# A change to a kernel

A Trainium2 kernel in raw Bass. Each change is traced through the code before it is run; then its result is given, and at the end why.

## The inputs

From the reference program:

~~~python
kernel_name = 'mk_gnn_preln_d1_gnn_r32_a22cc9'
_drawn_inputs = setup_inputs
def setup_inputs(seed: int=0):
    np.random.seed(seed)
    _w = jnp.asarray
    def _rec_inputs():
        import jax
        import jax.numpy as jnp
        _gk = jax.random.key(seed)
        x = -0.000202 + 1 * jax.random.normal(jax.random.fold_in(_gk, 1), (50000, 128), jnp.float32)
        src = jax.random.randint(jax.random.fold_in(_gk, 2), (25000,), 0, 50000, jnp.int32)
        dst = jnp.minimum((50000 * jax.random.uniform(jax.random.fold_in(_gk, 3), (25000,)) ** 2.0).astype(jnp.int32), 49999)
        _o = jnp.argsort(dst, stable=True)
        src = src[_o]
        dst = dst[_o]
        edge_weight = jax.random.uniform(jax.random.fold_in(_gk, 12), (25000,), jnp.float32, 0.0, 0.999998)
        return (x, src, dst, edge_weight)
    x, src, dst, edge_weight = _rec_inputs()
    def _L0_gnn_setup():
        import jax, jax.numpy as jnp
        import numpy as np
        N, E, H = (50000, 25000, 128)
        LN_EPS = 1e-05
        def layer_norm(x, gamma, beta):
            mu = jnp.mean(x, axis=-1, keepdims=True)
            var = jnp.mean((x - mu) ** 2, axis=-1, keepdims=True)
            return (x - mu) * jax.lax.rsqrt(var + LN_EPS) * gamma + beta
        key = jax.random.key(seed)
        ks = jax.random.split(key, 8)
        sc = 1.0 / np.sqrt(2 * H)
        return {'x': jax.random.normal(ks[0], (N, H), dtype=jnp.float32), 'edge_index': jax.random.randint(ks[1], (2, E), 0, N, dtype=jnp.int64), 'edge_weights': jax.random.uniform(ks[2], (E,), dtype=jnp.float32), 'msg_w': jax.random.normal(ks[3], (2 * H, H), dtype=jnp.float32) * sc, 'msg_b': jnp.zeros((H,), jnp.float32), 'msg_g': jnp.ones((H,), jnp.float32), 'msg_beta': jnp.zeros((H,), jnp.float32), 'upd_w': jax.random.normal(ks[4], (2 * H, H), dtype=jnp.float32) * sc, 'upd_b': jnp.zeros((H,), jnp.float32), 'upd_g': jnp.ones((H,), jnp.float32), 'upd_beta': jnp.zeros((H,), jnp.float32), 'gate_w': jax.random.normal(ks[5], (H, 1), dtype=jnp.float32) / np.sqrt(H), 'gate_b': jnp.zeros((1,), jnp.float32)}
    _L0_gnn_all = _L0_gnn_setup()
    _L0_gnn_in = {k: v for k, v in _L0_gnn_all.items() if k in ('msg_w', 'msg_b', 'msg_g', 'msg_beta', 'upd_w', 'upd_b', 'upd_g', 'upd_beta', 'gate_w', 'gate_b')}
    del _L0_gnn_all
    return {'x': x, 'src': src, 'dst': dst, 'edge_weight': edge_weight, 'L0_gnn_msg_w': _L0_gnn_in['msg_w'], 'L0_gnn_msg_b': _L0_gnn_in['msg_b'], 'L0_gnn_msg_g': _L0_gnn_in['msg_g'], 'L0_gnn_msg_beta': _L0_gnn_in['msg_beta'], 'L0_gnn_upd_w': _L0_gnn_in['upd_w'], 'L0_gnn_upd_b': _L0_gnn_in['upd_b'], 'L0_gnn_upd_g': _L0_gnn_in['upd_g'], 'L0_gnn_upd_beta': _L0_gnn_in['upd_beta'], 'L0_gnn_gate_w': _L0_gnn_in['gate_w'], 'L0_gnn_gate_b': _L0_gnn_in['gate_b']}
def setup_inputs(seed=0):
    import zlib
    import numpy as np
    out = dict(_drawn_inputs(seed))
    spreads = {'L0_gnn_msg_b': (0.0, 0.659),
     'L0_gnn_msg_g': (1.0, 0.6),
     'L0_gnn_msg_beta': (0.0, 0.8),
     'L0_gnn_upd_b': (0.0, 0.1),
     'L0_gnn_upd_g': (1.0, 0.2),
     'L0_gnn_upd_beta': (0.0, 0.276)}
    factors = {}
    for name, (base, spread) in spreads.items():
        noise = np.random.default_rng([zlib.crc32(name.encode()), seed]).standard_normal(out[name].shape)
        drawn = base * np.exp(spread * noise) if base else spread * noise
        out[name] = jnp.asarray(drawn.astype(out[name].dtype))
    for name, factor in factors.items():
        out[name] = (out[name] * factor).astype(out[name].dtype)
    return out
~~~

## The kernel

This version passes the check below. Parts that the changes do not touch are left out, as marked.

~~~python
from contextlib import ExitStack
import concourse.bass as bass
from concourse import mybir
N, E, H = 50000, 25000, 128
P = 128
G = 4
NG = -(-N // (P * G))
LAST_BASE = N - P * G
J = 196
EG = J // G
EPAD = P * J
FULL = E // J
REST = E - FULL * J
RING = 30
EPS = 1e-5
FAR = float(1 << 20)
NO_NODE = 1 << 17
XS = 8
BORDERS1, VIOLATIONS, FLAG, BORDERS2, MATRICES, INDICES, WEIGHTS = 3, 7, 8, 10, 14, 26, 34
f32, bf16, i32 = mybir.dt.float32, mybir.dt.bfloat16, mybir.dt.int32
u32, u8 = mybir.dt.uint32, mybir.dt.uint8
ALU, ACT, AX = mybir.AluOpType, mybir.ActivationFunctionType, mybir.AxisListType
class Group:
    def __init__(self, at, turn=None, un=0):
        self.at, self.turn, self.un = at, turn, un
    def back(self, k):
        return Group(self.at - k, self.turn, self.un)
    def times(self, c, d=0):
        return c * self.at + d if self.turn is None else self.turn * (c * self.un) + (c * self.at + d)
    def rounds(self, c, d=0, ring=4):
        a = c * (self.at // ring) + d
        return a if self.turn is None else self.turn * (c * self.un // ring) + a
class Steps:
    def __init__(self, sem, per):
        self.sem, self.per, self.eng, self.g, self.n = sem, per, None, None, 0
    def begin(self, eng, g):
        self.eng, self.g, self.n = eng, g, 0
    def mark(self, ins):
        self.n += 1
        assert self.n <= self.per
        ins.then_inc(self.sem, 1)
    def wait(self):
        self.eng.wait_ge(self.sem, self.g.times(self.per, self.n))
    def after(self, eng, g, n=None):
        eng.wait_ge(self.sem, g.times(self.per, self.per if n is None else n))
def run_steps(eng, step, n_groups, skew, lead, un):
    turns = (n_groups - 1 - lead) // un
    stop = lead + turns * un
    for s in range(lead):
        step(Group(s))
    with eng.Fori(0, turns) as i:
        for u in range(un):
            step(Group(lead + u, i, un))
    for s in range(stop, n_groups + skew):
        step(Group(s))
def live(g, n_groups):
    return g.turn is not None or 0 <= g.at < n_groups
def beyond(g, n):
    return g.turn is not None or g.at >= n
def build(nc, x, src, dst, edge_weight, msg_w, msg_b, msg_g, msg_beta, upd_w, upd_b, upd_g, upd_beta,
# ... lines 61 to 63 left out
    with ctx:
        def sb(name, shape, dt=f32):
            return ctx.enter_context(nc.sbuf_tensor(name, shape, dt))
        def sem(name):
            return ctx.enter_context(nc.semaphore(name))
        def sem4(name):
            return [sem(f"{name}{i}") for i in range(4)]
        sums_dram = nc.dram_tensor("running_sums", (EPAD, H), f32).ap()
        sorted_dram = nc.dram_tensor("sorted_edges", (EPAD, 4), i32).ap()
        ring = sb("ring", [P, RING * 2 * G * H])
        work = sb("work", [P, 14 * G * H])
        o = work[:, 0:4 * G * H].rearrange("p (a k h) -> p a k h", a=4, h=H)
        t_buf = work[:, 4 * G * H:8 * G * H].rearrange("p (a k h) -> p a k h", a=4, h=H)
        ht_dst = work[:, 8 * G * H:12 * G * H].rearrange("p (a f) -> p a f", a=4)
        ht_src = work[:, 12 * G * H:14 * G * H].rearrange("p (a f) -> p a f", a=2)
        hrow = sb("hrow", [P, 4, G, H])
        acc = sb("acc", [P, 4, G, H])
        at_ = sb("at", [P, 2, G * H])
        xload = sb("xload", [P, XS, G, H])
        junk = sb("junk", [P, 2, G, H], bf16)
        w_all = sb("w_all", [P, 4, H])
        w_u1 = sb("w_u1", [P, H + 1])
        w_ug = sb("w_ug", [P, H])
        g_msg = sb("g_msg", [P, H])
        be_msg = sb("be_msg", [P, H])
        g_upd = sb("g_upd", [P, H])
        be_upd = sb("be_upd", [P, H])
        ident = sb("ident", [P, P])
        ones = hrow[:, 0, 0, :]
        below = hrow[:, 0, 1, :]
        above = hrow[:, 0, 2, :]
        bias = hrow[0:1, 1:4, :, :].rearrange("p a b h -> p (a b h)")[:, 0:3 * (3 * H + 1)].rearrange(
            "p (c h) -> p c h", c=3)
        bias_sum = sb("bias_sum", [1, 2])
        bias_b = sb("bias_b", [1, 3, 3 * H + 1], bf16)
        bias3 = sb("bias3", [3, 3 * H + 1], bf16)
        ones3 = sb("ones3", [3, P], bf16)
        wmean = sb("wmean", [P, 4])
        st = sb("st", [P, 4, 2 * G, 6])
# ... lines 103 to 122 left out
        def pre(i, n=J):
            return prep[:, i * (J + 4):i * (J + 4) + n]
# ... lines 125 to 131 left out
        TAIL_SLOT = EG - RING
        tail_x, tail_h, tail_f, tail_a, tail_o = (
            ring[:, (TAIL_SLOT * 2 * G + k) * H:(TAIL_SLOT * 2 * G + k + 1) * H] for k in range(5))
# ... lines 135 to 141 left out
        pt = ctx.enter_context(nc.psum_tensor("pt", [P, 2, G * H], f32))
        pm = ctx.enter_context(nc.psum_tensor("pm", [P, G, H], f32))
        pa = ctx.enter_context(nc.psum_tensor("pa", [P, G * H], f32))
        py = ctx.enter_context(nc.psum_tensor("py", [P, 2, G, 2 * H], f32))
# ... lines 146 to 166 left out
        def stages(kind, names):
            return {n: Steps(sem(f"{kind}_{n}"), per) for n, per in names.items()}
# ... lines 169 to 183 left out
        nd = stages("node", common)
        tl = stages("tail", common)
        tl.update(stages("tail", {"msg": 1, "sum": 1, "aflip": 1, "at": 1}))
        ed = stages("edge", {**common, "h": 2, "ht": 1,
# ... lines 188 to 193 left out
                             "aflip": 1})
        def rows4(v):
            return v.rearrange("p (k h) -> p k h", h=H)
        def yg(g):
            return pm if g.at % 2 == 0 else rows4(pa[:, :])
        def slot(g, part, base=None, n=G):
            if g.turn is None:
                a = (g.at % RING) * 2 * G * H + part * G * H
                return rows4(ring[:, a:a + n * H])
            return rows4(ring[:, bass.ds(base + part * G * H, n * H)])
        def slot_base(eng, g):
            return None if g.turn is None else eng.snap((g.times(1) % RING) * (2 * G * H))
        def column(t, c, k):
            return t[:, c + k:c + k + 1] if isinstance(c, int) else t[:, bass.ds(c + k, 1)]
        def one_mark(L, eng, g, ins):
            L.begin(eng, g)
            L.mark(ins)
        def row_stats(L, g, rows, at):
            for m in range(rows.shape[1]):
                last = nc.vector.bn_stats(st[:, g.at % 4, at + m, :], rows[:, m, :])
            return last
        def aggregate(L, g, n):
            for m in range(n):
                last = nc.vector.bn_aggr(mv[:, (g.at + 1) % 4, m, :], st[:, g.at % 4, m, :])
            L.mark(last)
        def logs(act, d, s, k):
            one_mark(d["ln"], act, s, nc.scalar.activation(lnv[:, s.at % 4, 0:k], mv[:, s.at % 4, 0:k, 1], ACT.Ln,
                                                           bias=eps_col[:, :]))
        def rstds(act, d, s, k):
            act.wait_ge(d["ln"].sem, s.times(1, 1))
            one_mark(d["rstd"], act, s, nc.scalar.activation(rs[:, s.at % 4, 0:k], lnv[:, s.at % 4, 0:k], ACT.Exp,
                                                             scale=-0.5))
        def minus_mean(dve, d, g, n):
            d["rstd"].after(dve, g.back(-1))
            s4 = (g.at + 1) % 4
            one_mark(d["nb"], dve, g, nc.vector.scalar_tensor_tensor(
                nb[:, s4, 0:n], mv[:, s4, 0:n, 0], -1.0, rs[:, s4, 0:n], ALU.mult, ALU.mult))
        def h_rows(g, dest, rows, at):
            s4 = (g.at + 1) % 4
            for m in range(rows.shape[1]):
                last = nc.scalar.activation(dest[:, m, :], rows[:, m, :], ACT.Relu, bias=nb[:, s4, at + m:at + m + 1],
                                            scale=rs[:, s4, at + m:at + m + 1])
            return last
        def squares(prod, slot, at, n=G, j=0):
            for k in range(n):
                last = nc.scalar.activation(junk[:, j, k, :], prod[:, k, 0:H], ACT.Square, scale=float(H) ** -0.5,
                                            accum_out=mv[:, slot, at + k, 1:2])
            return last
        def post(act, d, g, slot, at, n=G):
            d["upd"].after(act, g)
            squares(py[:, g.at % 2], slot, at, n)
            one_mark(d["post"], act, g, nc.scalar.activation(ge[:, g.at % 2, 0:n], py[:, g.at % 2, 0:n, H], ACT.Exp,
                                                             scale=-1.0))
        def gated_relu(act, d, g, n=G):
            d["beta"].after(act, g)
            for k in range(n):
                last = nc.scalar.activation(t_buf[:, g.at % 4, k, :], t_buf[:, g.at % 4, k, :], ACT.Relu,
                                            scale=gt[:, g.at % 4, k:k + 1])
            one_mark(d["relu"], act, g, last)
        def gain(dve, d, g, which, n=G):
            L, b = d["gain"], g.at % 4
            if which == 0:
                d["post"].after(dve, g)
                L.begin(dve, g)
                L.mark(nc.vector.tensor_scalar(e1[:, b, 0:n], ge[:, g.at % 2, 0:n], 1.0, None, ALU.add))
            elif which == 1:
                L.wait()
                L.mark(nc.vector.reciprocal(gt[:, b, 0:n], e1[:, b, 0:n]))
            else:
                L.wait()
                L.mark(nc.vector.tensor_scalar(omg[:, b, 0:n], gt[:, b, 0:n], -1.0, 1.0, ALU.mult, ALU.add))
        def mix_row(g, k, h, xr, dest):
            return nc.vector.scalar_tensor_tensor(dest[:, k, :], h[:, k, :], omg[:, g.at % 4, k:k + 1], xr[:, k, :],
                                                  ALU.mult, ALU.add)
        def over_rows(v, n=G):
            return v[:, :].unsqueeze(1).to_broadcast([P, n, H])
        def by_std(t, prod, g, slot, at, second, op, n=G):
            for k in range(n):
                last = nc.vector.scalar_tensor_tensor(t[:, k, :], prod[:, k, 0:H], rs[:, slot, at + k:at + k + 1],
                                                      second[:, :], ALU.mult, op)
            return last
        def beta(dve, d, g, t, by, n=G, name="beta", after="gamma"):
            d[after].after(dve, g)
            one_mark(d[name], dve, g, nc.vector.tensor_tensor(t, t, over_rows(by, n), ALU.add))
        def final(pool, d, g, dest, n=G):
            d["relu"].after(pool, g)
            one_mark(d["final"], pool, g, nc.gpsimd.tensor_tensor(dest, dest, t_buf[:, g.at % 4, 0:n, :], ALU.add))
        block = ctx.enter_context(nc.Block())
        @block.sync
        def _(sp):
            sp.wait_ge(s_memset, 1)
            for dest, a in ((src_i, src), (dst_i, dst), (w_f, edge_weight)):
                sp.dma_start(dest[0:FULL, :], a[0:FULL * J].rearrange("(p j) -> p j", j=J)).then_inc(s_e, 16)
                sp.dma_start(dest[FULL:FULL + 1, 0:REST], a[FULL * J:E].rearrange("(p j) -> p j", p=1)).then_inc(s_e, 16)
            sp.dma_start(w_all[:, 0:2, :], msg_w.rearrange("(a p) h -> p a h", p=P)).then_inc(s_w, 16)
            sp.dma_start(w_all[:, 2:4, :], upd_w.rearrange("(a p) h -> p a h", p=P)).then_inc(s_w, 16)
            sp.dma_start(w_u1[:, H:H + 1], gate_w).then_inc(s_w, 16)
            sp.dma_start(bias[0:1, 0, 0:H], msg_b.rearrange("(a h) -> a h", a=1)).then_inc(s_w, 16)
            sp.dma_start(bias[0:1, 0, H:2 * H], upd_b.rearrange("(a h) -> a h", a=1)).then_inc(s_w, 16)
            sp.dma_start(bias[0:1, 0, 2 * H:2 * H + 1], gate_b.rearrange("(a h) -> a h", a=1)).then_inc(s_w, 16)
            for dest, a in ((g_msg, msg_g), (be_msg, msg_beta), (g_upd, upd_g), (be_upd, upd_beta)):
                sp.dma_start(dest[:, :], a.partition_broadcast(P)).then_inc(s_w, 16)
            sp.wait_ge(s_bsplit, 1)
            sp.dma_start(bias3[:, :], bias_b[0:1, :, :]).then_inc(s_b3, 16)
            def base(g):
                return LAST_BASE if g.turn is None and g.at == NG - 1 else g.times(P * G)
            def rows(t, g):
                b = base(g)
                v = t[b:b + P * G, :] if g.turn is None else t[bass.ds(b, P * G), :]
                return v.rearrange("(p k) h -> p k h", k=G)
            def node_step(s):
                if live(s, NG):
                    if beyond(s, XS):
                        nd["mix"].after(sp, s.back(XS))
                    sp.dma_start(xload[:, s.at % XS], rows(x, s)).then_inc(s_x[s.at % XS], 16)
                g = s.back(XS)
                if live(g, NG):
                    nd["final"].after(sp, g)
                    if g.turn is None and g.at == NG - 1:
                        q = g.back(1)
                        sp.wait_ge(s_st[q.at % 4], q.rounds(16, 16))
                    sp.dma_start(rows(out, g), o[:, g.at % 4]).then_inc(s_st[g.at % 4], 16)
            run_steps(sp, node_step, NG, XS, 9, 8)
            sums_v = sums_dram.rearrange("(p j) h -> p j h", j=J)
            def edge_step(g):
                ed["sum"].after(sp, g)
                c = g.times(G)
                v = sums_v[:, c:c + G, :] if g.turn is None else sums_v[:, bass.ds(c, G), :]
                sp.dma_start(v, acc[:, g.at % 4]).then_inc(s_sums[g.at % 4], 16)
            run_steps(sp, edge_step, EG, 0, 9, 4)
            for i in range(4):
                sp.wait_ge(s_st[i], 16 * len(range(i, NG, 4)))
                sp.wait_ge(s_sums[i], 16 * len(range(i, EG, 4)))
                sp.wait_ge(s_scat[i], 16 * G * len(range(i, EG, 4)))
            sp.wait_ge(s_to, 16)
        @block.gpsimd
        def _(pool):
            nc.gpsimd.memset(ones[:, :], 1.0)
            nc.gpsimd.memset(eps_col[:, :], EPS)
            nc.gpsimd.memset(ones3[:, :], 1.0)
            nc.gpsimd.iota(tidx[:, 2:3], [[0, 1]], base=0, channel_multiplier=J).then_inc(s_const, 1)
            pool.wait_ge(s_const, 1)
            nc.gpsimd.affine_select(out=ident[:, :], in_=ones[:, :], compare_op=ALU.is_equal, fill=0.0, base=0,
# ... lines 337 to 339 left out
            nc.gpsimd.affine_select(out=above[:, :], in_=ones[:, :], compare_op=ALU.is_gt, fill=0.0, base=0,
                                    pattern=[[-1, P]], channel_multiplier=1).then_inc(s_const, 1)
            pool.wait_ge(s_prep, FLAG)
            unordered = pool.value_load(flag_i[0:1, 0:1], min_val=0, max_val=1)
            with pool.If(unordered > 0):
# ... lines 345 to 347 left out
                with pool.Fori(0, J) as t:
                    nc.gpsimd.tensor_copy(stage_r[:, :], rank_i[:, bass.ds(t, 1)])
                    nc.gpsimd.tensor_copy(stage_e[:, :], rec[:, bass.ds(t * 4, 4)]).then_inc(s_stage, 1)
                    pool.wait_ge(s_stage, t + 1)
                    pool.reg_alu(last_row, last_row, EPAD - 1, ALU.min)
# ... lines 353 to 359 left out
            with pool.Else():
                pool.nop()
            pool.wait_ge(s_prep, INDICES)
            if_tail = dict(bounds_check=N - 1, oob_is_err=False)
            def gather(dest, rows, idx, s):
                pool.indirect_dma_start(out=dest, out_offset=None, in_=rows,
                                        in_offset=bass.IndirectOffsetOnAxis(ap=idx, axis=0),
                                        **(if_tail if rows is x else {})).then_inc(s, 16)
            def scatter(rows, idx, s):
                pool.indirect_dma_start(out=out, out_offset=bass.IndirectOffsetOnAxis(ap=idx, axis=0),
                                        in_=rows, in_offset=None, **if_tail).then_inc(s, 16)
            def gather_row(g, n):
                if n == 0 and g >= 4:
                    pool.wait_ge(s_gath[g % 4], 2 * G * 16 * (g // 4))
                c = g * G + n % G
                gather(slot(Group(g), n // G)[:, n % G, :], x, (gidx if n >= G else src_i)[:, c:c + 1], s_gath[g % 4])
            def gather_group(g):
                for n in range(2 * G):
                    gather_row(g, n)
            done = 0
            for g in range(NG):
                upto = min(RING * 2 * G, (g + 4) * RING * 2 * G // NG)
                for n in range(done, upto):
                    gather_row(n // (2 * G), n % (2 * G))
                done = upto
                final(pool, nd, Group(g), o[:, g % 4])
            for i in range(4):
                pool.wait_ge(s_st[i], 16 * len(range(i, NG, 4)))
            for g in range(EG):
                final(pool, ed, Group(g), o[:, g % 4])
                pool.wait_ge(ed["final"].sem, g + 1)
                for k in range(G):
                    c = g * G + k
# ... lines 393 to 397 left out
            for i in range(4):
                pool.wait_ge(s_sums[i], 16 * len(range(i, EG, 4)))
            gather(tail_f, sums_dram, tidx[:, 2:3], s_tf)
            final(pool, tl, Group(0), tail_o.unsqueeze(1), 1)
            pool.wait_ge(tl["final"].sem, 1)
            scatter(tail_o, tidx[:, 1:2], s_to)
            pool.wait_ge(s_to, 16)
        @block.vector
        def _(dve):
            prep_n = [0]
            def link(ins):
                prep_n[0] += 1
                ins.then_inc(s_prep, 1)
                dve.wait_ge(s_prep, prep_n[0])
# ... lines 412 to 437 left out
            with dve.If(unordered > 0):
                fall = [0]
                def flink(ins, n=None):
                    fall[0] += 1
                    ins.then_inc(s_fall, 1)
                    dve.wait_ge(s_fall, fall[0] if n is None else n)
                nc.vector.memset(keys[:, E:EPAD], float(NO_NODE))
                nc.vector.memset(rec[:, :], 0)
# ... lines 446 to 449 left out
                with dve.Fori(0, J) as t:
# ... lines 451 to 458 left out
                    nc.vector.tensor_scalar(key_cols[:, :, bass.ds(t, 1)], key_cols[:, :, bass.ds(t, 1)], 0.5, None,
                                            ALU.subtract)
                    nc.vector.tensor_tensor(col[:, 7:8], col[:, 4:5], col[:, 5:6], ALU.add).then_inc(s_fall, 1)
                    dve.wait_ge(s_fall, t * 3 + 3)
                    nc.vector.tensor_tensor(rank_i[:, bass.ds(t, 1)], col[:, 7:8], col[:, 6:7],
                                            ALU.add).then_inc(s_fall, 1)
                    dve.wait_ge(s_fall, t * 3 + 4)
                rec_v = rec[:, :].rearrange("p (j c) -> p j c", c=4)
# ... lines 467 to 527 left out
            for a in range(2):
                last = nc.vector.tensor_scalar(bias[0:1, 0, a * H:(a + 1) * H], bias[0:1, 0, a * H:(a + 1) * H],
                                               bias_sum[0:1, a:a + 1], None, ALU.subtract)
            link(last)
            nc.vector.tensor_copy(w_u1[:, 0:H], w_all[:, 2, :])
            nc.vector.tensor_tensor(w_ug[:, :], w_all[:, 2, :], g_upd[:, :], ALU.mult)
            link(nc.vector.tensor_tensor(bias[0:1, 0, 2 * H + 1:3 * H + 1], bias[0:1, 0, H:2 * H], g_upd[0:1, :], ALU.mult))
            link(nc.vector.tensor_copy(bias_b[0:1, 0, :], bias[0:1, 0, :]))
            link(nc.vector.tensor_tensor(bias[0:1, 1, :], bias[0:1, 0, :], bias_b[0:1, 0, :], ALU.subtract))
            link(nc.vector.tensor_copy(bias_b[0:1, 1, :], bias[0:1, 1, :]))
            link(nc.vector.tensor_tensor(bias[0:1, 2, :], bias[0:1, 1, :], bias_b[0:1, 1, :], ALU.subtract))
            nc.vector.tensor_copy(bias_b[0:1, 2, :], bias[0:1, 2, :]).then_inc(s_bsplit, 1)
            dve.wait_ge(s_bsplit, 1)
            assert prep_n[0] == WEIGHTS, prep_n
            def node_step(s):
                g = s.back(3)
                fin, new = live(g, NG), live(s, NG)
                if fin:
                    gain(dve, nd, g, 0)
                if new:
                    dve.wait_ge(s_x[s.at % XS], s.rounds(16, 16, XS))
                    L = nd["stats"]
                    row_stats(L, s, xload[:, s.at % XS, 0:1], 0)
                if fin:
                    gain(dve, nd, g, 1)
                if new:
                    row_stats(L, s, xload[:, s.at % XS, 1:2], 1)
                if fin:
                    gain(dve, nd, g, 2)
                if new:
                    L.begin(dve, s)
                    L.mark(row_stats(L, s, xload[:, s.at % XS, 2:4], 2))
                    L.wait()
                if live(s.back(1), NG):
                    minus_mean(dve, nd, s.back(1), G)
                if new:
                    aggregate(L, s, G)
                if fin:
                    if beyond(g, 4):
                        dve.wait_ge(s_st[g.at % 4], g.rounds(16))
                    nd["gain"].after(dve, g)
                    for k in range(G):
                        last = mix_row(g, k, hrow[:, g.at % 4], xload[:, g.at % XS], o[:, g.at % 4])
                    one_mark(nd["mix"], dve, g, last)
                    nd["rstd"].after(dve, s)
                    one_mark(nd["beta"], dve, g, by_std(t_buf[:, g.at % 4], yg(g), g, s.at % 4, G, be_upd, ALU.add))
            run_steps(dve, node_step, NG, 4, 9, 8)
            nc.vector.memset(acc[:, 3, G - 1, :], 0.0).then_inc(s_bsplit, 1)
            dve.wait_ge(s_bsplit, 2)
            for i in range(4):
                dve.wait_ge(s_st[i], 16 * len(range(i, NG, 4)))
            def edge_step(s):
                g, m = s.back(6), s.back(4)
# ... lines 581 to 583 left out
                if new:
                    dve.wait_ge(s_gath[s.at % 4], s.rounds(2 * G * 16, 2 * G * 16))
                    at = slot_base(dve, s)
                    L = ed["stats"]
# ... lines 588 to 597 left out
                if live(q, EG):
                    if beyond(q, 4):
                        dve.wait_ge(s_sums[q.at % 4], q.rounds(16))
                    ed["rstd"].after(dve, s)
                    one_mark(ed["gamma_m"], dve, q, by_std(acc[:, q.at % 4], pm, q, s.at % 4, 2 * G, g_msg, ALU.mult))
                if new:
                    L.begin(dve, s)
                    L.mark(row_stats(L, s, slot(s, 1, at), G))
                if fin:
                    if beyond(g, 4):
# ... lines 608 to 610 left out
                if summing:
# ... lines 612 to 614 left out
                    S = ed["sum"]
# ... lines 616 to 628 left out
                    L.wait()
                if fin:
                    ed["rstd"].after(dve, s)
                    one_mark(ed["gamma"], dve, g, by_std(t_buf[:, g.at % 4], py[:, g.at % 2], g, s.at % 4, 3 * G, g_upd, ALU.mult))
                if new:
                    aggregate(L, s, 2 * G)
                if live(q, EG):
                    beta(dve, ed, q, acc[:, q.at % 4], be_msg, G, "beta_m", "gamma_m")
                if fin:
                    beta(dve, ed, g, t_buf[:, g.at % 4], be_upd)
                if live(q, EG):
                    c = q.times(G)
# ... lines 641 to 649 left out
            L = tl["stats"]
# ... lines 651 to 662 left out
            tl["gain"].after(dve, z)
            one_mark(tl["mix"], dve, z, mix_row(z, 0, th, tx, tail_o.unsqueeze(1)))
            dve.wait_ge(tl["rstd"].sem, 2)
            one_mark(tl["gamma"], dve, z, by_std(t_buf[:, 0], py[:, 0], z, 2, 0, g_upd, ALU.mult, 1))
            beta(dve, tl, z, t_buf[:, 0, 0:1], be_upd, 1)
        @block.scalar
        def _(act):
            nc.scalar.preload_act_table_set("natural_log_exp_and_others")
            act.wait_ge(s_prep, WEIGHTS)
            def evacuate(d, g, dest, source, func, stage, flip):
                d[flip].after(act, g)
                one_mark(d[stage], act, g, nc.scalar.activation(dest, source, func))
            def node_step(s):
                if live(s.back(1), NG):
                    nd["stats"].after(act, s.back(1))
                if live(s.back(3), NG):
                    nd["post"].after(act, s.back(3))
                logs(act, nd, s, 2 * G)
                g = s.back(2)
                if live(g, NG):
                    evacuate(nd, g, ht_dst[:, g.at % 4, :], pt[:, g.at % 2, :], ACT.Copy, "ht", "flip")
                rstds(act, nd, s, 2 * G)
                if live(s.back(4), NG):
                    gated_relu(act, nd, s.back(4))
                if live(s.back(2), NG):
                    post(act, nd, s.back(2), (s.at + 1) % 4, G)
                g = s.back(1)
                if live(g, NG):
                    nd["nb"].after(act, g)
                    one_mark(nd["h"], act, g, h_rows(g, hrow[:, g.at % 4], xload[:, g.at % XS], 0))
            run_steps(act, node_step, NG, 4, 9, 8)
            def edge_step(s):
                if live(s.back(1), EG):
                    ed["stats"].after(act, s.back(1))
                if live(s.back(6), EG):
                    ed["post"].after(act, s.back(6))
                if live(s.back(3), EG):
                    ed["square_m"].after(act, s.back(3))
                logs(act, ed, s, 4 * G)
                g = s.back(2)
                if live(g, EG):
                    ed["flip"].after(act, g)
                    nc.scalar.activation(ht_src[:, g.at % 2, :], pt[:, 0, :], ACT.Copy)
                rstds(act, ed, s, 4 * G)
                if live(g, EG):
                    one_mark(ed["ht"], act, g, nc.scalar.activation(ht_dst[:, g.at % 4, :], pt[:, 1, :], ACT.Copy))
                if live(s.back(7), EG):
                    gated_relu(act, ed, s.back(7))
                if live(s.back(5), EG):
                    post(act, ed, s.back(5), (s.at + 1) % 4, 3 * G)
                g = s.back(1)
                if live(g, EG):
                    ed["nb"].after(act, g)
                    at = slot_base(act, g)
                    H_ = ed["h"]
                    H_.begin(act, g)
                    H_.mark(h_rows(g, hrow[:, g.at % 4], slot(g, 0, at), 0))
                if live(s.back(2), EG):
                    ed["msg"].after(act, s.back(2))
                    one_mark(ed["square_m"], act, s.back(2), squares(pm, (s.at + 1) % 4, 2 * G, G, 1))
                if live(g, EG):
                    H_.mark(h_rows(g, h_dst[:, g.at % XS], slot(g, 1, at), G))
                g = s.back(4)
                if live(g, EG):
                    evacuate(ed, g, at_[:, g.at % 2, :], pa[:, :], ACT.Copy, "at", "aflip")
            run_steps(act, edge_step, EG, 7, 9, 8)
            z = Group(0)
            tl["stats"].after(act, z)
            one_mark(tl["ln"], act, z, nc.scalar.activation(lnv[:, 1, 0:1], mv[:, 1, 0:1, 1], ACT.Ln, bias=eps_col[:, :]))
            tl["ln"].after(act, z)
            one_mark(tl["rstd"], act, z, nc.scalar.activation(rs[:, 1, 0:1], lnv[:, 1, 0:1], ACT.Exp, scale=-0.5))
# ... lines 734 to 738 left out
            tl["post"].after(act, z)
            nc.scalar.activation(lnv[:, 2, 0:1], mv[:, 2, 0:1, 1], ACT.Ln, bias=eps_col[:, :]).then_inc(tl["ln"].sem, 1)
            act.wait_ge(tl["ln"].sem, 2)
            nc.scalar.activation(rs[:, 2, 0:1], lnv[:, 2, 0:1], ACT.Exp, scale=-0.5).then_inc(tl["rstd"].sem, 1)
            gated_relu(act, tl, z, 1)
        @block.tensor
        def _(pe):
            def flip(dest, rows):
                for k in range(rows.shape[1]):
                    last = nc.tensor.transpose(dest[:, k * H:(k + 1) * H], rows[:, k, :], ident[:, :])
                return last
            def add_bias(dest, lo, hi):
                return nc.tensor.matmul(dest, ones3[:, :], bias3[:, lo:hi], start=False, stop=True)
            def spread(dest, column_spread):
                return nc.tensor.matmul(dest, column_spread, ident[:, :], start=True, stop=True)
            pe.wait_ge(s_const, 2)
            pe.wait_ge(s_prep, BORDERS1)
            spread(pm[:, 0, :], dbf).then_inc(s_prep_pe, 1)
            pe.wait_ge(s_prep, VIOLATIONS)
            nc.tensor.matmul(pm[0:1, 2, 0:1], col[:, 2:3], ones[:, 0:1], start=True, stop=True).then_inc(s_prep_pe, 1)
            pe.wait_ge(s_prep, BORDERS2)
            spread(pm[:, 0, :], dbf)
            spread(pm[:, 1, :], dbl).then_inc(s_prep_pe, 1)
            pe.wait_ge(s_prep, MATRICES)
            nc.tensor.matmul(pm[:, 2, 0:1], carry_m[:, :], col[:, 9:10], start=True, stop=True)
            nc.tensor.matmul(pm[:, 2, 1:2], m2, col[:, 10:11], start=True, stop=True).then_inc(s_prep_pe, 1)
            pe.wait_ge(s_b3, 16)
            pe.wait_ge(s_prep, WEIGHTS)
            def node_step(s):
                g = s.back(2)
                if live(g, NG):
                    nd["ht"].after(pe, g)
                    if beyond(g, 2):
                        nd["beta"].after(pe, g.back(2))
                    for k in range(G):
                        cols = ht_dst[:, g.at % 4, k * H:(k + 1) * H]
                        nc.tensor.matmul(py[:, g.at % 2, k, 0:H + 1], cols, w_u1[:, :], start=True, stop=False)
                        add_bias(py[:, g.at % 2, k, 0:H + 1], H, 2 * H + 1)
                        nc.tensor.matmul(yg(g)[:, k, :], cols, w_ug[:, :], start=True, stop=False)
                        last = add_bias(yg(g)[:, k, :], 2 * H + 1, 3 * H + 1)
                    one_mark(nd["upd"], pe, g, last)
                g = s.back(1)
                if live(g, NG):
                    nd["h"].after(pe, g)
                    one_mark(nd["flip"], pe, g, flip(pt[:, g.at % 2, :], hrow[:, g.at % 4]))
            run_steps(pe, node_step, NG, 2, 9, 8)
            def edge_step(s):
                g = s.back(2)
                if live(g, EG):
                    ed["ht"].after(pe, g)
                    if beyond(g, 1):
                        ed["gamma_m"].after(pe, g.back(1))
                    else:
                        nd["beta"].after(pe, Group(NG - 1))
                    for k in range(G):
                        nc.tensor.matmul(pm[:, k, :], ht_src[:, g.at % 2, k * H:(k + 1) * H], w_all[:, 0, :],
                                         start=True, stop=False)
                        nc.tensor.matmul(pm[:, k, :], ht_dst[:, g.at % 4, k * H:(k + 1) * H], w_all[:, 1, :],
                                         start=False, stop=False)
                        last = add_bias(pm[:, k, :], 0, H)
                    one_mark(ed["msg"], pe, g, last)
                g = s.back(4)
                if live(g, EG):
                    ed["sum"].after(pe, g)
                    one_mark(ed["aflip"], pe, g, flip(pa[:, :], acc[:, g.at % 4]))
                g = s.back(1)
                if live(g, EG):
                    ed["h"].after(pe, g)
                    flip(pt[:, 0, :], hrow[:, g.at % 4])
                    one_mark(ed["flip"], pe, g, flip(pt[:, 1, :], h_dst[:, g.at % XS]))
                g = s.back(4)
                if live(g, EG):
                    if beyond(g, 2):
                        ed["gamma"].after(pe, g.back(2))
                    ed["at"].after(pe, g)
                    for k in range(G):
                        nc.tensor.matmul(py[:, g.at % 2, k, 0:H + 1], ht_dst[:, g.at % 4, k * H:(k + 1) * H],
                                         w_u1[:, :], start=True, stop=False)
                        nc.tensor.matmul(py[:, g.at % 2, k, 0:H], at_[:, g.at % 2, k * H:(k + 1) * H], w_all[:, 3, :],
                                         start=False, stop=False)
                        last = add_bias(py[:, g.at % 2, k, 0:H + 1], H, 2 * H + 1)
                    one_mark(ed["upd"], pe, g, last)
            run_steps(pe, edge_step, EG, 4, 9, 8)
            z = Group(0)
            nc.tensor.matmul(pm[:, 0, :], carry_m[:, :], acc[:, (EG - 1) % 4, G - 1, :], start=True, stop=True
                             ).then_inc(tl["msg"].sem, 1)
            tl["h"].after(pe, z)
            nc.tensor.transpose(pt[:, 0, 0:H], tail_h, ident[:, :]).then_inc(tl["flip"].sem, 1)
            pe.wait_ge(tl["sum"].sem, 1)
            nc.tensor.transpose(pa[:, 0:H], tail_a, ident[:, :]).then_inc(tl["aflip"].sem, 1)
            tl["ht"].after(pe, z)
            tl["at"].after(pe, z)
            nc.tensor.matmul(py[:, 0, 0, 0:H + 1], ht_dst[:, 0, 0:H], w_u1[:, :], start=True, stop=False)
            nc.tensor.matmul(py[:, 0, 0, 0:H], at_[:, 1, 0:H], w_all[:, 3, :], start=False, stop=False)
            add_bias(py[:, 0, 0, 0:H + 1], H, 2 * H + 1).then_inc(tl["upd"].sem, 1)
INPUTS = ["x", "src", "dst", "edge_weight"] + ["L0_gnn_" + n for n in (
    "msg_w", "msg_b", "msg_g", "msg_beta", "upd_w", "upd_b", "upd_g", "upd_beta", "gate_w", "gate_b")]
def kernel(**inputs):
    import numpy as np
    import concourse.bacc as bacc
    from concourse.bass_utils import run_bass_kernel_spmd
    nc = bacc.Bacc("TRN2", target_bir_lowering=False, num_devices=1)
    arrays, args = {}, []
    for name in INPUTS:
        a = np.ascontiguousarray(inputs[name])
        arrays[f"in_{name}"] = a
        args.append(nc.dram_tensor(f"in_{name}", a.shape, mybir.dt.from_np(a.dtype), kind="ExternalInput").ap())
    out = nc.dram_tensor("out", (N, H), f32, kind="ExternalOutput").ap()
    build(nc, *args, out)
    r = run_bass_kernel_spmd(nc, [arrays], core_ids=[0])
    return r.results[0]["out"]
~~~

## The check

Each version is built for the chip and then run in the instruction-level simulator with its race detector on. The run must end, and the outputs must be finite and agree with the reference within bounds. A version can fail by a data race, a semaphore race, a deadlock, NaN or inf, wrong values, a read of memory that it has not written, or a refusal by the build. The simulator fills memory that was never written with NaN and refuses most reads of bytes that still belong to an earlier tile. The race detector takes semaphore waits and drains, with what follows from them, as order. Queue order serves between TensorE's matmuls and transposes, except in the row-tile case below; on another engine it does not order a compute instruction's write after an earlier compute instruction's read, whatever the distance. It also counts as data races, when nothing orders them, two engines on one PSUM bank and 32-partition quadrant, reads included; two matmuls from different row tiles of one tiling mode into one bank and quadrant; and two Pool instructions in which different Q7 cores both read or both write the same 16 partitions, the cores being counted from each operand's start partition. A wait on an engine's compute instruction covers its earlier compute instructions. Most reads of SBUF or PSUM bytes last written under another tensor's name are refused, padding included.

## Change 1, to the kernel above

~~~diff
--- before.py
+++ after.py
@@ -16,7 +16,7 @@
 FAR = float(1 << 20)
 NO_NODE = 1 << 17
 XS = 8
-BORDERS1, VIOLATIONS, FLAG, BORDERS2, MATRICES, INDICES, WEIGHTS = 3, 7, 8, 10, 14, 26, 34
+BORDERS1, VIOLATIONS, FLAG, BORDERS2, MATRICES, INDICES, WEIGHTS = 3, 7, 8, 10, 14, 26, 33
 f32, bf16, i32 = mybir.dt.float32, mybir.dt.bfloat16, mybir.dt.int32
 u32, u8 = mybir.dt.uint32, mybir.dt.uint8
 ALU, ACT, AX = mybir.AluOpType, mybir.ActivationFunctionType, mybir.AxisListType
@@ -83,7 +83,6 @@
         junk = sb("junk", [P, 2, G, H], bf16)
         w_all = sb("w_all", [P, 4, H])
         w_u1 = sb("w_u1", [P, H + 1])
-        w_ug = sb("w_ug", [P, H])
         g_msg = sb("g_msg", [P, H])
         be_msg = sb("be_msg", [P, H])
         g_upd = sb("g_upd", [P, H])
@@ -92,11 +91,11 @@
         ones = hrow[:, 0, 0, :]
         below = hrow[:, 0, 1, :]
         above = hrow[:, 0, 2, :]
-        bias = hrow[0:1, 1:4, :, :].rearrange("p a b h -> p (a b h)")[:, 0:3 * (3 * H + 1)].rearrange(
+        bias = hrow[0:1, 1:4, :, :].rearrange("p a b h -> p (a b h)")[:, 0:3 * (2 * H + 1)].rearrange(
             "p (c h) -> p c h", c=3)
         bias_sum = sb("bias_sum", [1, 2])
-        bias_b = sb("bias_b", [1, 3, 3 * H + 1], bf16)
-        bias3 = sb("bias3", [3, 3 * H + 1], bf16)
+        bias_b = sb("bias_b", [1, 3, 2 * H + 1], bf16)
+        bias3 = sb("bias3", [3, 2 * H + 1], bf16)
         ones3 = sb("ones3", [3, P], bf16)
         wmean = sb("wmean", [P, 4])
         st = sb("st", [P, 4, 2 * G, 6])
@@ -194,8 +193,6 @@
                              "aflip": 1})
         def rows4(v):
             return v.rearrange("p (k h) -> p k h", h=H)
-        def yg(g):
-            return pm if g.at % 2 == 0 else rows4(pa[:, :])
         def slot(g, part, base=None, n=G):
             if g.turn is None:
                 a = (g.at % RING) * 2 * G * H + part * G * H
@@ -267,17 +264,17 @@
                                                   ALU.mult, ALU.add)
         def over_rows(v, n=G):
             return v[:, :].unsqueeze(1).to_broadcast([P, n, H])
-        def by_std(t, prod, g, slot, at, second, op, n=G):
+        def by_std(t, prod, slot, at, row, n=G):
             for k in range(n):
                 last = nc.vector.scalar_tensor_tensor(t[:, k, :], prod[:, k, 0:H], rs[:, slot, at + k:at + k + 1],
-                                                      second[:, :], ALU.mult, op)
+                                                      row[:, :], ALU.mult, ALU.mult)
             return last
         def beta(dve, d, g, t, by, n=G, name="beta", after="gamma"):
             d[after].after(dve, g)
             one_mark(d[name], dve, g, nc.vector.tensor_tensor(t, t, over_rows(by, n), ALU.add))
-        def final(pool, d, g, dest, n=G):
-            d["relu"].after(pool, g)
-            one_mark(d["final"], pool, g, nc.gpsimd.tensor_tensor(dest, dest, t_buf[:, g.at % 4, 0:n, :], ALU.add))
+        def final(eng, vec, d, g, dest, n=G):
+            d["relu"].after(eng, g)
+            one_mark(d["final"], eng, g, vec.tensor_tensor(dest, dest, t_buf[:, g.at % 4, 0:n, :], ALU.add))
         block = ctx.enter_context(nc.Block())
         @block.sync
         def _(sp):
@@ -382,11 +379,10 @@
                 for n in range(done, upto):
                     gather_row(n // (2 * G), n % (2 * G))
                 done = upto
-                final(pool, nd, Group(g), o[:, g % 4])
+                final(pool, nc.gpsimd, nd, Group(g), o[:, g % 4])
             for i in range(4):
                 pool.wait_ge(s_st[i], 16 * len(range(i, NG, 4)))
             for g in range(EG):
-                final(pool, ed, Group(g), o[:, g % 4])
                 pool.wait_ge(ed["final"].sem, g + 1)
                 for k in range(G):
                     c = g * G + k
@@ -398,7 +394,6 @@
             for i in range(4):
                 pool.wait_ge(s_sums[i], 16 * len(range(i, EG, 4)))
             gather(tail_f, sums_dram, tidx[:, 2:3], s_tf)
-            final(pool, tl, Group(0), tail_o.unsqueeze(1), 1)
             pool.wait_ge(tl["final"].sem, 1)
             scatter(tail_o, tidx[:, 1:2], s_to)
             pool.wait_ge(s_to, 16)
@@ -530,8 +525,6 @@
                                                bias_sum[0:1, a:a + 1], None, ALU.subtract)
             link(last)
             nc.vector.tensor_copy(w_u1[:, 0:H], w_all[:, 2, :])
-            nc.vector.tensor_tensor(w_ug[:, :], w_all[:, 2, :], g_upd[:, :], ALU.mult)
-            link(nc.vector.tensor_tensor(bias[0:1, 0, 2 * H + 1:3 * H + 1], bias[0:1, 0, H:2 * H], g_upd[0:1, :], ALU.mult))
             link(nc.vector.tensor_copy(bias_b[0:1, 0, :], bias[0:1, 0, :]))
             link(nc.vector.tensor_tensor(bias[0:1, 1, :], bias[0:1, 0, :], bias_b[0:1, 0, :], ALU.subtract))
             link(nc.vector.tensor_copy(bias_b[0:1, 1, :], bias[0:1, 1, :]))
@@ -540,7 +533,7 @@
             dve.wait_ge(s_bsplit, 1)
             assert prep_n[0] == WEIGHTS, prep_n
             def node_step(s):
-                g = s.back(3)
+                g = s.back(4)
                 fin, new = live(g, NG), live(s, NG)
                 if fin:
                     gain(dve, nd, g, 0)
@@ -563,15 +556,16 @@
                 if new:
                     aggregate(L, s, G)
                 if fin:
+                    nd["rstd"].after(dve, s)
+                    one_mark(nd["gamma"], dve, g, by_std(t_buf[:, g.at % 4], py[:, g.at % 2], s.at % 4, G, g_upd))
                     if beyond(g, 4):
                         dve.wait_ge(s_st[g.at % 4], g.rounds(16))
                     nd["gain"].after(dve, g)
                     for k in range(G):
                         last = mix_row(g, k, hrow[:, g.at % 4], xload[:, g.at % XS], o[:, g.at % 4])
                     one_mark(nd["mix"], dve, g, last)
-                    nd["rstd"].after(dve, s)
-                    one_mark(nd["beta"], dve, g, by_std(t_buf[:, g.at % 4], yg(g), g, s.at % 4, G, be_upd, ALU.add))
-            run_steps(dve, node_step, NG, 4, 9, 8)
+                    beta(dve, nd, g, t_buf[:, g.at % 4], be_upd)
+            run_steps(dve, node_step, NG, 5, 9, 8)
             nc.vector.memset(acc[:, 3, G - 1, :], 0.0).then_inc(s_bsplit, 1)
             dve.wait_ge(s_bsplit, 2)
             for i in range(4):
@@ -599,7 +593,7 @@
                     if beyond(q, 4):
                         dve.wait_ge(s_sums[q.at % 4], q.rounds(16))
                     ed["rstd"].after(dve, s)
-                    one_mark(ed["gamma_m"], dve, q, by_std(acc[:, q.at % 4], pm, q, s.at % 4, 2 * G, g_msg, ALU.mult))
+                    one_mark(ed["gamma_m"], dve, q, by_std(acc[:, q.at % 4], pm, s.at % 4, 2 * G, g_msg))
                 if new:
                     L.begin(dve, s)
                     L.mark(row_stats(L, s, slot(s, 1, at), G))
@@ -629,11 +623,13 @@
                     L.wait()
                 if fin:
                     ed["rstd"].after(dve, s)
-                    one_mark(ed["gamma"], dve, g, by_std(t_buf[:, g.at % 4], py[:, g.at % 2], g, s.at % 4, 3 * G, g_upd, ALU.mult))
+                    one_mark(ed["gamma"], dve, g, by_std(t_buf[:, g.at % 4], py[:, g.at % 2], s.at % 4, 3 * G, g_upd))
                 if new:
                     aggregate(L, s, 2 * G)
                 if live(q, EG):
                     beta(dve, ed, q, acc[:, q.at % 4], be_msg, G, "beta_m", "gamma_m")
+                if live(s.back(7), EG):
+                    final(dve, nc.vector, ed, s.back(7), o[:, (s.at - 7) % 4])
                 if fin:
                     beta(dve, ed, g, t_buf[:, g.at % 4], be_upd)
                 if live(q, EG):
@@ -663,8 +659,9 @@
             tl["gain"].after(dve, z)
             one_mark(tl["mix"], dve, z, mix_row(z, 0, th, tx, tail_o.unsqueeze(1)))
             dve.wait_ge(tl["rstd"].sem, 2)
-            one_mark(tl["gamma"], dve, z, by_std(t_buf[:, 0], py[:, 0], z, 2, 0, g_upd, ALU.mult, 1))
+            one_mark(tl["gamma"], dve, z, by_std(t_buf[:, 0], py[:, 0], 2, 0, g_upd, 1))
             beta(dve, tl, z, t_buf[:, 0, 0:1], be_upd, 1)
+            final(dve, nc.vector, tl, z, tail_o.unsqueeze(1), 1)
         @block.scalar
         def _(act):
             nc.scalar.preload_act_table_set("natural_log_exp_and_others")
@@ -675,22 +672,22 @@
             def node_step(s):
                 if live(s.back(1), NG):
                     nd["stats"].after(act, s.back(1))
-                if live(s.back(3), NG):
-                    nd["post"].after(act, s.back(3))
+                if live(s.back(4), NG):
+                    nd["post"].after(act, s.back(4))
                 logs(act, nd, s, 2 * G)
+                if live(s.back(5), NG):
+                    gated_relu(act, nd, s.back(5))
+                rstds(act, nd, s, 2 * G)
                 g = s.back(2)
                 if live(g, NG):
                     evacuate(nd, g, ht_dst[:, g.at % 4, :], pt[:, g.at % 2, :], ACT.Copy, "ht", "flip")
-                rstds(act, nd, s, 2 * G)
-                if live(s.back(4), NG):
-                    gated_relu(act, nd, s.back(4))
-                if live(s.back(2), NG):
-                    post(act, nd, s.back(2), (s.at + 1) % 4, G)
+                if live(s.back(3), NG):
+                    post(act, nd, s.back(3), (s.at + 1) % 4, G)
                 g = s.back(1)
                 if live(g, NG):
                     nd["nb"].after(act, g)
                     one_mark(nd["h"], act, g, h_rows(g, hrow[:, g.at % 4], xload[:, g.at % XS], 0))
-            run_steps(act, node_step, NG, 4, 9, 8)
+            run_steps(act, node_step, NG, 5, 9, 8)
             def edge_step(s):
                 if live(s.back(1), EG):
                     ed["stats"].after(act, s.back(1))
@@ -717,14 +714,14 @@
                     H_ = ed["h"]
                     H_.begin(act, g)
                     H_.mark(h_rows(g, hrow[:, g.at % 4], slot(g, 0, at), 0))
-                if live(s.back(2), EG):
-                    ed["msg"].after(act, s.back(2))
-                    one_mark(ed["square_m"], act, s.back(2), squares(pm, (s.at + 1) % 4, 2 * G, G, 1))
                 if live(g, EG):
                     H_.mark(h_rows(g, h_dst[:, g.at % XS], slot(g, 1, at), G))
                 g = s.back(4)
                 if live(g, EG):
                     evacuate(ed, g, at_[:, g.at % 2, :], pa[:, :], ACT.Copy, "at", "aflip")
+                if live(s.back(2), EG):
+                    ed["msg"].after(act, s.back(2))
+                    one_mark(ed["square_m"], act, s.back(2), squares(pm, (s.at + 1) % 4, 2 * G, G, 1))
             run_steps(act, edge_step, EG, 7, 9, 8)
             z = Group(0)
             tl["stats"].after(act, z)
@@ -747,8 +744,10 @@
                 for k in range(rows.shape[1]):
                     last = nc.tensor.transpose(dest[:, k * H:(k + 1) * H], rows[:, k, :], ident[:, :])
                 return last
-            def add_bias(dest, lo, hi):
-                return nc.tensor.matmul(dest, ones3[:, :], bias3[:, lo:hi], start=False, stop=True)
+            def put_bias(dest, lo, hi):
+                n = dest.shape[1]
+                nc.tensor.matmul(dest, ones3[:, :], bias3[:, lo:hi].unsqueeze(1).to_broadcast([3, n, hi - lo]),
+                                 start=True, stop=False)
             def spread(dest, column_spread):
                 return nc.tensor.matmul(dest, column_spread, ident[:, :], start=True, stop=True)
             pe.wait_ge(s_const, 2)
@@ -769,13 +768,12 @@
                 if live(g, NG):
                     nd["ht"].after(pe, g)
                     if beyond(g, 2):
-                        nd["beta"].after(pe, g.back(2))
+                        nd["gamma"].after(pe, g.back(2))
+                    for k in range(0, G, 2):
+                        put_bias(py[:, g.at % 2, k:k + 2, 0:H + 1], H, 2 * H + 1)
                     for k in range(G):
-                        cols = ht_dst[:, g.at % 4, k * H:(k + 1) * H]
-                        nc.tensor.matmul(py[:, g.at % 2, k, 0:H + 1], cols, w_u1[:, :], start=True, stop=False)
-                        add_bias(py[:, g.at % 2, k, 0:H + 1], H, 2 * H + 1)
-                        nc.tensor.matmul(yg(g)[:, k, :], cols, w_ug[:, :], start=True, stop=False)
-                        last = add_bias(yg(g)[:, k, :], 2 * H + 1, 3 * H + 1)
+                        last = nc.tensor.matmul(py[:, g.at % 2, k, 0:H + 1], ht_dst[:, g.at % 4, k * H:(k + 1) * H],
+                                                w_u1[:, :], start=False, stop=k % 2 == 1)
                     one_mark(nd["upd"], pe, g, last)
                 g = s.back(1)
                 if live(g, NG):
@@ -788,14 +786,12 @@
                     ed["ht"].after(pe, g)
                     if beyond(g, 1):
                         ed["gamma_m"].after(pe, g.back(1))
-                    else:
-                        nd["beta"].after(pe, Group(NG - 1))
+                    put_bias(pm[:, :, :], 0, H)
                     for k in range(G):
                         nc.tensor.matmul(pm[:, k, :], ht_src[:, g.at % 2, k * H:(k + 1) * H], w_all[:, 0, :],
-                                         start=True, stop=False)
-                        nc.tensor.matmul(pm[:, k, :], ht_dst[:, g.at % 4, k * H:(k + 1) * H], w_all[:, 1, :],
                                          start=False, stop=False)
-                        last = add_bias(pm[:, k, :], 0, H)
+                        last = nc.tensor.matmul(pm[:, k, :], ht_dst[:, g.at % 4, k * H:(k + 1) * H], w_all[:, 1, :],
+                                                start=False, stop=k == G - 1)
                     one_mark(ed["msg"], pe, g, last)
                 g = s.back(4)
                 if live(g, EG):
@@ -810,13 +806,16 @@
                 if live(g, EG):
                     if beyond(g, 2):
                         ed["gamma"].after(pe, g.back(2))
+                    else:
+                        nd["gamma"].after(pe, Group(NG - 1))
                     ed["at"].after(pe, g)
+                    for k in range(0, G, 2):
+                        put_bias(py[:, g.at % 2, k:k + 2, 0:H + 1], H, 2 * H + 1)
                     for k in range(G):
-                        nc.tensor.matmul(py[:, g.at % 2, k, 0:H + 1], ht_dst[:, g.at % 4, k * H:(k + 1) * H],
-                                         w_u1[:, :], start=True, stop=False)
                         nc.tensor.matmul(py[:, g.at % 2, k, 0:H], at_[:, g.at % 2, k * H:(k + 1) * H], w_all[:, 3, :],
                                          start=False, stop=False)
-                        last = add_bias(py[:, g.at % 2, k, 0:H + 1], H, 2 * H + 1)
+                        last = nc.tensor.matmul(py[:, g.at % 2, k, 0:H + 1], ht_dst[:, g.at % 4, k * H:(k + 1) * H],
+                                                w_u1[:, :], start=False, stop=k % 2 == 1)
                     one_mark(ed["upd"], pe, g, last)
             run_steps(pe, edge_step, EG, 4, 9, 8)
             z = Group(0)
@@ -828,9 +827,10 @@
             nc.tensor.transpose(pa[:, 0:H], tail_a, ident[:, :]).then_inc(tl["aflip"].sem, 1)
             tl["ht"].after(pe, z)
             tl["at"].after(pe, z)
-            nc.tensor.matmul(py[:, 0, 0, 0:H + 1], ht_dst[:, 0, 0:H], w_u1[:, :], start=True, stop=False)
+            put_bias(py[:, 0, 0:1, 0:H + 1], H, 2 * H + 1)
             nc.tensor.matmul(py[:, 0, 0, 0:H], at_[:, 1, 0:H], w_all[:, 3, :], start=False, stop=False)
-            add_bias(py[:, 0, 0, 0:H + 1], H, 2 * H + 1).then_inc(tl["upd"].sem, 1)
+            nc.tensor.matmul(py[:, 0, 0, 0:H + 1], ht_dst[:, 0, 0:H], w_u1[:, :], start=False, stop=True
+                             ).then_inc(tl["upd"].sem, 1)
 INPUTS = ["x", "src", "dst", "edge_weight"] + ["L0_gnn_" + n for n in (
     "msg_w", "msg_b", "msg_g", "msg_beta", "upd_w", "upd_b", "upd_g", "upd_beta", "gate_w", "gate_b")]
 def kernel(**inputs):
~~~

### Trace

1. The hunks, in order.
   - WEIGHTS goes from 34 to 33.
   - `w_ug` is removed, and `bias`, `bias_b` and `bias3` narrow to 2*H+1 columns.
   - `yg` is removed, so `pm` and `pa` leave the node phase.
   - `by_std` always multiplies by a row. `final` takes an engine.
   - Pool keeps the node final. The edge and tail finals move to DVE.
   - Prep loses the `w_ug` product and one `link`.
   - The DVE node step finishes `s.back(4)`. It writes `gamma` into `t_buf` from `py`, then waits `s_st`, then does mix and `beta`. Skew is 5.
   - The DVE edge step adds a final for `s.back(7)`.
   - The ACT node step runs relu at back(5) and post at back(3), and `ht` moves after `rstds`. In the ACT edge step `square_m` goes last.
   - PE: `put_bias` opens each bank with start=True, and the weights then accumulate. The `py` guards become `gamma`.

2. Prep count. One linked instruction is gone: `link(nc.vector.tensor_tensor(bias[0:1, 0, 2 * H + 1:3 * H + 1] ...` counted one. The assert `prep_n[0] == WEIGHTS` therefore meets 33, and INDICES = 26 lies before it. The `w_u1` copy is unlinked but precedes later linked DVE instructions, and PE waits WEIGHTS. Consistent.

3. Are the `put_bias` operands legal?
   - `py[:, b, k:k+2, 0:H+1]` is [128, 2, 129], or 258 columns. One `b` of `py` is 4*256*4 = 4096 bytes, so k = 0,1 fill one 2 KiB bank and k = 2,3 the next.
   - The moving side is [3, 2, 129] with step 0 on the middle dim, and dim 0 is partitions. Stationary `ones3` is [3, 128]. Both are bf16.
   - `pm[:, :, :]` is 512 fp32, exactly one bank.
   - The Trainium skill's PSUM page says a first_mm matmul clears the whole bank's bits over the written quadrants, and later writes accumulate where the bit is set. There is only one start per bank, and it sets the bits of every column used afterwards. The sums are right, and two groups no longer open separately in one bank.

4. Does the node's py reuse hold? PE `upd(g)` at step g+2 waits `nd["gamma"].after(pe, g.back(2))`. That gamma is DVE step g+2. It follows `gain(dve, nd, g, 0)`, which waits `post`, so ACT's reads of `py` for g-2 are covered as well. `ge[g%2]` is rewritten by post(g+2), behind upd(g+2) and so gamma(g), after the gain read. Closed by the gamma wait.

5. Does the schedule block? Take DVE step 8.
   - gamma(4) needs rstd(8). ACT step 8 needs stats(7), post(4) (ACT step 7), relu(3), hence beta(3) from DVE step 7.
   - ACT step 7's post(4) needs upd(4), which needs gamma(2) from DVE step 6.
   - Every edge points back. At the end NG = 98 gives 11 turns, stop 97, and steps to 102: rstd(101) for g = 97 and relu(97) at step 102 both exist.
   No cycle.

6. Statistic slots. post(s-3) writes `mv[:, (s.at + 1) % 4, G + k, 1]`, and logs at s+1 read slot (s+1)%4. DVE at step s+1 uses `rs[:, (s+1) % 4, G..]` for g = s-3, the same group. Agrees.

7. Does `hrow` with four slots survive one more step of lag? Mix(g) reads `hrow[:, g.at % 4]` at DVE step g+4. ACT rewrites that slot with h(g+4) at step g+5 after `nd["nb"].after(act, g)` for group g+4. That nb is issued in DVE step g+5, after mix(g), so the wait covers the read. For `xload`, the load of s waits mix(s-8). Both hold.

8. Now `t_buf`, also four slots. Who reads slot g%4 last before gamma(g) writes it? relu(g-4) on ACT, then Pool's `final(pool, nc.gpsimd, nd, Group(g), o[:, g % 4])`, which reads `t_buf[:, g.at % 4, 0:n, :]`. Before the change the DVE write followed `dve.wait_ge(s_st[g.at % 4], g.rounds(16))`. That wait means store(g-4) landed, and SP issued the store after `nd["final"].after(sp, g)`. In the new order `one_mark(nd["gamma"], dve, g, by_std(t_buf[...` stands above that wait. The question is whether another path orders final(g-4) before it.

9. Test with g = 4, DVE step 8, slot 0. The write is gamma(4) and the read is Pool's final(0). Waits on DVE up to gamma(4):
   - `s_st` waits: step 7 has g = 3, where `beyond(g, 4)` is false. None yet.
   - `s_x[0]` for s = 8: SP step 8 issues the load after mix(0) only. `nd["final"].after(sp, g)` for group 0 comes after that load in the same step.
   - post(4), rstd(8), stats, gain: ACT and DVE semaphores. ACT and PE node steps wait on no Pool final, so nothing from Pool flows through them. rstd(8) does cover relu(0) on ACT, but not the Pool read that follows relu(0).
   No wait carries final(0).

10. A middle trip, g = 40, DVE step 44. Step 43 waited `s_st` for g = 39, so store(35) and final(35). The load of 44 was issued at SP step 44, after SP step 43's final(35). The read in question is final(36), which SP waits for only after issuing load 44. Pool runs its finals in order, so final(35) says nothing of final(36). Short by one group. At g = 97, DVE step 101, there is no new load and the last `s_st` wait was for g = 96, so store(92): final(93) is uncovered. The gap exists on every trip from g = 4.

11. Could the `s_st` wait in the same step help? It orders only mix and `beta`, issued after gamma's write. DVE and Pool are separate engines, so no queue order applies. The `o` buffer stays guarded: mix follows the wait. So the unordered pair is DVE writing and Pool reading `t_buf[:, g.at % 4]`.

12. Edge and tail, briefly. The first edge `py` write waits `nd["gamma"].after(pe, Group(NG - 1))`. In the first edge step `pm` has no node reader left. The DVE final of s-7 waits relu(s-7), from ACT step s, whose beta is DVE step s-1: no cycle in printed lines. Lines 608 to 610 and the summing lines are left out, so the edge guard of `o` and `t_buf` cannot be judged here, and nothing is rested on it.

13. Weighing. The build and the prep counts look sound, values would be right on most timings, and no cycle was found. The missing order on `t_buf` holds for every schedule, because no semaphore path joins Pool's final(g-4) to DVE's gamma(g). It is first met at group 4 in the node phase, ahead of any edge question. The forecast is a data race between `final` on Pool and `gamma` on DVE.

Verdict before the run: it fails with a data race (chance of passing: 5 in 100).

### Result

The version failed with a data race.

~~~text
RaceCondition: Single-core race (core 0)
WRITE(work) without proper synchronization with prior op READ(work) which is Pool instruction #22, but this WRITE is only synchronized with Pool instructions through #12.
Prior Instruction I-530 :  PL TensorTensor wait:S[node_relu]>=1 out=[dt.float32@work_set:[[7168, 128], [1, 512]]] in=[dt.float32@work_set:[[7168, 128], [1, 512]], dt.float32@work_set+2048:[[7168, 128], [1, 512]]] op=AluOpType.add  update:S[node_final]++1
Current Instruction I-2957 : DVE TensorScalarPtr wait:S[node_rstd]>=9 out=[dt.float32@work_set+2048:[[7168, 128], [1, 128]]] in=[dt.float32@py_set:[[2048, 128], [1, 128]], dt.float32@rs_set+4:[[64, 128], [1, 1]], dt.float32@g_upd_set:[[128, 128], [1, 128]]] op0=AluOpType.mult reverse0=False op1=AluOpType.mult reverse1=False apply_transpose=False is_tensor_scalar_addr=False is_scalar_tensor_tensor=True is_tensor_tensor_scan=False negate_second_output=False 
~~~

## Trying a fix

Steps 8 to 10 found it: Pool's I-530 is `final` of group 0 reading slot 0 of `t_buf`; DVE's I-2957, with `node_rstd` >= 9 at step 8, is `gamma` of group 4 writing it. The existing `s_st` wait must stand above that write.

~~~diff
--- before.py
+++ after.py
@@ -557,8 +557,8 @@
                     aggregate(L, s, G)
                 if fin:
+                    if beyond(g, 4):
+                        dve.wait_ge(s_st[g.at % 4], g.rounds(16))
                     nd["rstd"].after(dve, s)
                     one_mark(nd["gamma"], dve, g, by_std(t_buf[:, g.at % 4], py[:, g.at % 2], s.at % 4, G, g_upd))
-                    if beyond(g, 4):
-                        dve.wait_ge(s_st[g.at % 4], g.rounds(16))
                     nd["gain"].after(dve, g)
                     for k in range(G):
~~~

The store of g-4 follows Pool's `final` of g-4, so its landing orders that read before `gamma` of g, and `mix` stays guarded. The wait needs relu(g-4) from ACT step g+1, while DVE is at step g+4: no cycle, no count changed. The risk is in the edge phase: its last `final` on DVE needs skew 7 in a left-out `run_steps` line, and the edge guards are likely, not shown. Chance of passing: 85 in 100.

The patched version passed the check.

The run confirms the order on `t_buf` in the simulator; the patched version was not run on a chip. The patch cures the fault, but `gamma` can no longer overlap the store of g-4. The cause's "must stand above" is too strong: `nd["final"].after(dve, g.back(4))` there would also order the read. The forecast guessed at left-out lines for the edge skew and guards; no run tested them alone.

## Why change 1 failed

A write into a reused buffer needs a wait that covers the other engine's last read. Before the change, the `s_st` wait protected `t_buf` as well as `o`, since SP issues each store after Pool's `final`. The Trainium skill's architecture page says engines run in parallel, synchronise only through semaphores, and that unsynchronised access to the same memory is a real hazard. If Pool lagged far enough, `final(0)` could add some of group 4's `gamma` values (not run).

The trace in hindsight. The forecast before the first run was right. Steps 8 to 10 decided it, and they hold.

Step 12 left lines 608 to 610 and the summing lines unjudged. The patched version, which keeps change 1's other hunks, passed with the unseen edge guards, the `put_bias` operands of step 3 and the schedule of step 5 in place; no run tested any of them alone.

To carry over. When a statement that writes a reused buffer is moved or split off, check that some wait, directly or through what follows from it, still covers the buffer's previous readers on other engines before the first write, not merely before a later write in the same step.
